# A change to a kernel

A Trainium2 kernel in raw Bass. Each change is traced through the code before it is run; then its result is given, and at the end why.

## The inputs

From the reference program:

~~~python
kernel_name = 'mk_conv_seq_d4_conv_nchw512_r4_0f64cb'
~~~

The reference program's inputs, by name, type and shape:

~~~text
x: float32 [8, 128, 32, 32]
L0_conv_gn_w: float32 [128]
L0_conv_gn_b: float32 [128]
L0_conv_qkv_w: float32 [384, 128]
L0_conv_qkv_b: float32 [384]
L0_conv_proj_w: float32 [128, 128]
L0_conv_proj_b: float32 [128]
L1_conv_gamma: float32 [128]
L1_conv_beta: float32 [128]
L1_conv_w_qkv: float32 [384, 128]
L1_conv_b_qkv: float32 [384]
L1_conv_w_proj: float32 [128, 128]
L1_conv_b_proj: float32 [128]
L2_conv_gn_gamma: float32 [128]
L2_conv_gn_beta: float32 [128]
L2_conv_wq: float32 [128, 128]
L2_conv_bq: float32 [128]
L2_conv_wk: float32 [128, 128]
L2_conv_bk: float32 [128]
L2_conv_wv: float32 [128, 128]
L2_conv_bv: float32 [128]
L2_conv_wp: float32 [128, 128]
L2_conv_bp: float32 [128]
L3_conv_gamma: float32 [128]
L3_conv_beta: float32 [128]
L3_conv_wq: float32 [128, 128]
L3_conv_bq: float32 [128]
L3_conv_wk: float32 [128, 128]
L3_conv_bk: float32 [128]
L3_conv_wv: float32 [128, 128]
L3_conv_bv: float32 [128]
L3_conv_wo: float32 [128, 128]
L3_conv_bo: float32 [128]
~~~

## The kernel

This version passes the check below. Parts that the changes do not touch are left out, as marked.

~~~python
from contextlib import ExitStack
import concourse.bass as bass
from concourse import mybir
ALU = mybir.AluOpType
ACT = mybir.ActivationFunctionType
# ... lines 6 to 11 stand in the diff
HALF = 512
TILES = T // P
GROUP = 4
HEADS = 8
CH = P // HEADS
QUAD = 4
TERMS = 6
KS = TERMS * CH
KM = KS + 3
W_Q, W_K, W_V, W_GAMMA, W_BETA, W_BQ, W_BK = 0, P, 2 * P, 3 * P, 3 * P + 1, 3 * P + 2, 3 * P + 3
NG = 3 * P + 4
W_P, W_BP = NG, NG + P
NO = P + 1
def set_up_constants(nc, pool, gmat, ident, ready):
    nc.gpsimd.memset(gmat[:, :], 1.0 / GROUP).then_inc(ready, 1)
    pool.wait_ge(ready, 1)
    blocks = gmat[:, :].rearrange("p (g r) -> p g r", r=GROUP)
    nc.gpsimd.affine_select(out=blocks, in_=blocks, compare_op=ALU.is_ge, fill=0.0, base=0,
                            pattern=[[-GROUP, P // GROUP], [0, GROUP]], channel_multiplier=1).then_inc(ready, 1)
    pool.wait_ge(ready, 2)
    nc.gpsimd.affine_select(out=blocks, in_=blocks, compare_op=ALU.is_ge, fill=0.0, base=GROUP - 1,
                            pattern=[[GROUP, P // GROUP], [0, GROUP]], channel_multiplier=-1).then_inc(ready, 1)
    nc.gpsimd.memset(ident[:, :], 0.0).then_inc(ready, 1)
    pool.wait_ge(ready, 4)
    nc.gpsimd.affine_select(out=ident[:, :], in_=ident[:, :], compare_op=ALU.not_equal, fill=1.0, base=0,
                            pattern=[[-1, P]], channel_multiplier=1).then_inc(ready, 1)
class Own:
    def __init__(self, eng, sem):
        self.eng, self.sem, self.n = eng, sem, 0
    def mark(self, instruction):
        instruction.then_inc(self.sem, 1)
        self.n += 1
    def wait(self):
        self.eng.wait_ge(self.sem, self.n)
    def done(self, instruction):
        self.mark(instruction)
        self.wait()
    def drain(self):
        self.eng.sem_inc(self.sem, -self.n)
        self.n = 0
def many_heads(nc, ctx0, x, w, bv, out):
# ... lines 53 to 55 left out
    MH = UNITS // 2
    AVG, MAX1, K0, K1, Q0, Q1, V0, V1, MAX0, O0, O1 = 0, 1, 3, 4, 5, 6, 8, 9, 12, 14, 15
    PAIRS = 2 * B // 2
    CONSTS = 13
    ctx = ExitStack()
    with ctx:
        def sb(name, shape, dt=F32):
            return ctx.enter_context(nc.sbuf_tensor("h_" + name, shape, dt))
        def psum(name, shape):
            return ctx.enter_context(nc.psum_tensor("h_" + name, shape, F32))
        def sem(name):
            return ctx0.enter_context(nc.semaphore("h_" + name))
        qrep = [sb(f"qrep{i}", [P, 2, HEADS, HALF], BF16) for i in range(2)]
        krep = [sb(f"krep{i}", [P, HEADS, T], BF16) for i in range(2)]
        vT = [sb(f"vT{i}", [P, TILES, HEADS, 32]) for i in range(2)]
# ... lines 71 to 73 left out
        x_in = sb("x_in", [P, T])
        x_res = sb("x_res", [P, T])
        wg = sb("wg", [P, NG])
        wo = sb("wo", [P, NO])
        bvb = sb("bvb", [P, P])
        h = sb("h", [P, T])
        full = {"q": sb("qf", [P, T]), "k": sb("kf", [P, T])}
# ... lines 81 to 87 left out
        attn = sb("attn", [P, T])
# ... lines 89 to 99 left out
        co = sb("co", [P, 6])
        exponent = sb("exponent", [P, 1])
        s_ps = [psum(f"s{i}", [P, 2, HALF]) for i in range(2)]
        st_ps = [psum(f"st{i}", [P, HALF]) for i in range(2)]
        pv_ps = psum("pv", [P, HALF])
        misc = psum("misc", [P, HALF])
        misc_bf = misc[:, :].bitcast(BF16)
        consts = sem("consts")
# ... lines 108 to 113 left out
        misc_act = sem("misc_act")
        misc_dve = sem("misc_dve")
        misc_for_act = sem("misc_for_act")
        misc_for_dve = sem("misc_for_dve")
        stats_ready = sem("stats_ready")
        coef_ready = sem("coef_ready")
        scale_ready = sem("scale_ready")
        h_ready = sem("h_ready")
# ... lines 122 to 133 left out
        attn_ready = sem("attn_ready")
        y_ready = sem("y_ready")
        g_in = sem("g_in")
        rep_dma, load_dma, av_dma, den_dma, copy_dma, store_dma = (
            sem(n) for n in ("rep_dma", "load_dma", "av_dma", "den_dma", "copy_dma", "store_dma"))
        act_own, dve_own, pool_own = sem("act_own"), sem("dve_own"), sem("pool_own")
        block = ctx.enter_context(nc.Block())
        @block.sync
        def _(sp):
            def load_g(row, layer):
                sp.dma_start(x_in[:, :], row).then_inc(load_dma, 16)
                sp.dma_start(wg[:, :], w[layer, :, 0:NG]).then_inc(load_dma, 16)
                sp.dma_start(bvb[:, :], bv[layer, :, :].to_broadcast([P, P])).then_inc(load_dma, 16)
# ... lines 147 to 159 left out
            def gather(quad):
                sp.dma_start(den_dram[quad * QUAD:(quad + 1) * QUAD, :], av[quad][CH:P:32, :]).then_inc(av_dma, 16)
                for j in range(QUAD):
                    to = (quad * QUAD + j) * CH
# ... lines 164 to 232 left out
        def _(pool):
# ... lines 234 to 246 left out
            def split(n, which):
                pool.wait_ge(evacuated, n)
                tt, whole, (lead, middle, last) = nc.gpsimd.tensor_tensor, full[which][:, :], (parts[which][:, p, :] for p in range(3))
                own.done(tt(middle, whole, lead, ALU.subtract))
                own.done(tt(rest[:, :], whole, lead, ALU.subtract))
                own.done(tt(last, rest[:, :], middle, ALU.subtract))
                pool.sem_inc(parts_ready, 1)
            def stage_g(u):
                pool.wait_ge(coef_ready, u + 1)
                tt = nc.gpsimd.tensor_tensor
                own.done(tt(co[:, 4:5], co[:, 1:2], exponent[:, :], ALU.pow))
                own.done(tt(co[:, 2:3], co[:, 4:5], wg[:, W_GAMMA:W_GAMMA + 1], ALU.mult))
                own.done(tt(co[:, 5:6], gs[:, 0:1], co[:, 2:3], ALU.mult))
                tt(co[:, 3:4], wg[:, W_BETA:W_BETA + 1], co[:, 5:6], ALU.subtract).then_inc(scale_ready, 1)
                split(2 * u + 1, "k")
                split(2 * u + 2, "q")
            def normalise(n):
                pool.wait_ge(o_in, n)
                nc.gpsimd.tensor_tensor(attn[:, :], num[:, :], rrep[:, :], ALU.mult).then_inc(attn_ready, 1)
# ... lines 266 to 306 left out
            def coefficients(n):
                dve.wait_ge(misc_for_dve, n)
                own.done(nc.vector.tensor_copy(gs[:, :], misc[:, 0:2]))
                dve.sem_inc(misc_dve, 1)
                own.done(nc.vector.scalar_tensor_tensor(out=co[:, 0:1], in0=gs[:, 0:1], scalar=gs[:, 0:1],
                                                        in1=gs[:, 1:2], op0=ALU.mult, op1=ALU.subtract))
                nc.vector.tensor_scalar(co[:, 1:2], co[:, 0:1], -1.0, EPS, ALU.mult, ALU.add).then_inc(coef_ready, 1)
            def values(n, par, c, last=None):
                dve.wait_ge(misc_for_dve, n)
                nc.vector.tensor_tensor(
                    vT[par][:, 4 * c:4 * c + 4, :, 0:CH],
                    misc[:, :].rearrange("p (s h c) -> p s h c", s=4, h=HEADS),
                    bvb[:, :].rearrange("p (a h c) -> p a h c", a=1, h=HEADS).to_broadcast([P, 4, HEADS, CH]),
                    ALU.add).then_inc(misc_dve, 1)
# ... lines 321 to 323 left out
            def output(n, c):
                dve.wait_ge(misc_for_dve, n)
                own.done(nc.vector.scalar_tensor_tensor(
                    out=y[:, c * HALF:(c + 1) * HALF], in0=misc[:, :], scalar=wo[:, P:P + 1],
                    in1=x_res[:, c * HALF:(c + 1) * HALF], op0=ALU.add, op1=ALU.add))
                if c == 0:
                    dve.sem_inc(misc_dve, 1)
                dve.sem_inc(y_ready, 1)
            def maximum(n, unit):
                dve.wait_ge(scores_ready, n + 1)
                reduce = nc.vector.tensor_reduce(nmax[:, unit:unit + 1], s_ps[n % 2][:, :, :], AX.XY, ALU.max, negate=True)
                if unit % MH != MH - 1:
                    reduce.then_inc(max_done, 1)
                else:
                    own.done(reduce)
                    dve.sem_inc(max_done, 1)
                    dve.sem_inc(nmax_ready, 1)
# ... lines 341 to 386 left out
        def _(act):
            own = Own(act, act_own)
            def evacuate(n, which, c, hold=False):
                act.wait_ge(misc_for_act, n)
                bias = wg[:, W_BQ:W_BQ + 1] if which == "q" else wg[:, W_BK:W_BK + 1]
                cols = slice(c * HALF, (c + 1) * HALF)
                own.mark(nc.scalar.activation(full[which][:, cols], misc[:, :], ACT.Identity, bias=bias))
# ... lines 394 to 396 left out
            def normalise(c):
                cols = slice(c * HALF, (c + 1) * HALF)
                nc.scalar.activation(h[:, cols], x_in[:, cols], ACT.Identity, bias=co[:, 3:4],
                                     scale=co[:, 2:3]).then_inc(h_ready, 1)
# ... lines 401 to 403 left out
            def send_max_rows(step, th):
                own.wait()
                act.sem_inc(misc_act, 1)
                par, quad = step // 2 % 2, step % 2
# ... lines 408 to 430 left out
            with act.Fori(0, PAIRS):
                for s in range(4):
                    u, quad = s // 2, s % 2
                    base = 8 * u + 6 * quad
                    order = [MAX1, MAX0] if quad else [MAX1, K0, K1, Q0, Q1, MAX0]
                    for k in range(GROUPS):
                        g = GROUPS * s + k
                        act.wait_ge(pv_done, g + 1)
                        for j in range(QUAD):
                            n = QUAD * g + j
                            act.wait_ge(st_ready, n + 1)
                            nc.scalar.activation(probs[g % 2][:, j, :], st_ps[j % 2][:, :], ACT.Exp,
                                                 scale=1.0 / CH ** 0.5).then_inc(exp_done, 1)
# ... lines 444 to 487 left out
        def _(pe):
            def project(c, column, ready):
                nc.tensor.matmul(misc[:, :], wg[:, column:column + P], h[:, c * HALF:(c + 1) * HALF],
                                 start=True, stop=True).then_inc(ready, 1)
            def project_values(c):
                for n in range(4):
                    t = 4 * c + n
                    last = nc.tensor.matmul(misc[:, n * P:(n + 1) * P], h[:, t * P:(t + 1) * P],
                                            wg[:, W_V:W_V + P], start=True, stop=True)
                last.then_inc(misc_for_dve, 1)
            def project_output(c):
                nc.tensor.matmul(misc[:, :], wo[:, 0:P], attn[:, c * HALF:(c + 1) * HALF],
                                 start=True, stop=True).then_inc(misc_for_dve, 1)
# ... lines 501 to 505 left out
            def row_scores(n, par, quad, unit, halves=(0, 1)):
                th, head, tile = unit // MH, quad * QUAD + unit % MH // (TILES // 2), unit % (TILES // 2)
                for c in halves:
                    last = nc.tensor.matmul(s_ps[n % 2][:, c, :], qrep[par][0:KS, th, head, tile * P:(tile + 1) * P],
# ... lines 510 to 537 left out
            pe.sem_inc(stats_ready, -1)
            pe.sem_inc(misc_dve, -3)
            pe.sem_inc(h_ready, -2)
            pe.sem_inc(misc_act, -4)
# ... lines 542 to 544 left out
            with pe.Fori(0, PAIRS):
                for s in range(4):
                    u, quad = s // 2, s % 2
                    par = u
# ... lines 549 to 552 left out
                    def products(k):
                        g = GROUPS * s + k
                        pe.wait_ge(exp_done, QUAD * (g + 1))
                        if k % TILES == 0:
                            pe.wait_ge(pv_free, 2 * s + k // TILES + 1)
                        for j in range(QUAD):
                            last = nc.tensor.matmul(pv_ps[32 * j:32 * j + 32, :],
                                                    vT[par][:, k % TILES, quad * QUAD + j, :], probs[g % 2][:, j, :],
                                                    start=(k % TILES == 0), stop=(k % TILES == TILES - 1))
                        last.then_inc(pv_done, 1)
                    def in_shared_bank(k):
                        if k == MAX1:
                            if quad == 0:
                                pe.wait_ge(misc_dve, d + 1)
                            pe.wait_ge(nparts_ready, 2 * s + 1)
                            transpose_max(1)
                        elif k == MAX0:
                            if quad == 0:
                                pe.wait_ge(misc_dve, d + 3)
                            else:
                                pe.wait_ge(misc_act, a + 8)
# ... lines 574 to 577 left out
                        elif k == AVG:
                            pe.wait_ge(misc_act, a + 1)
                            pe.wait_ge(stats_ready, u + 1)
                            average()
                        elif k == K0:
                            pe.wait_ge(misc_act, a + 2)
                            pe.wait_ge(h_ready, 2 * (u + 1))
                            project(0, W_K, misc_for_act)
                        elif k == K1:
                            pe.wait_ge(misc_act, a + 3)
                            project(1, W_K, misc_for_act)
                        elif k == Q0:
                            pe.wait_ge(misc_act, a + 4)
                            project(0, W_Q, misc_for_act)
                        elif k == Q1:
                            pe.wait_ge(misc_act, a + 5)
                            project(1, W_Q, misc_for_act)
                        elif k == V0:
                            pe.wait_ge(misc_act, a + 6)
                            project_values(0)
                        elif k == V1:
                            pe.wait_ge(misc_dve, d + 2)
                            project_values(1)
                        elif k == O0:
                            pe.wait_ge(misc_act, a + 7)
                            pe.wait_ge(attn_ready, u + 1)
                            project_output(0)
                        elif k == O1:
                            pe.wait_ge(misc_dve, d + 4)
                            project_output(1)
                    def m_unit(unit, half):
                        if half == 0:
                            pe.wait_ge(max_done, UNITS * s + unit + 1)
                        row_scores(unit, mpar, mquad, unit, (half,))
                    m_unit(0, 0)
                    for k in range(GROUPS):
                        th, st = k // TILES, k % TILES
                        if st == 0:
                            pe.wait_ge(mrow_dma, 16 * (2 * s + th + 1))
                        for j in range(QUAD):
# ... lines 618 to 621 left out
                            nc.tensor.matmul(st_ps[j % 2][:, :], krep[par][0:KM, head, st * P:(st + 1) * P],
                                             qrep[par][0:KM, th, head, :],
# ... lines 624 to 627 left out
                            if j == 1:
                                m_unit(2 * k + 1, 1)
                                in_shared_bank(k)
                            if j == 2 and k >= 1:
                                products(k - 1)
                            if j == 3 and k < GROUPS - 1:
                                m_unit(2 * k + 2, 0)
                    products(GROUPS - 1)
                pe.sem_inc(mrow_dma, -16 * 8)
                pe.sem_inc(rep_ready, -2)
                pe.sem_inc(exp_done, -4 * GROUPS * QUAD)
                pe.sem_inc(max_done, -4 * UNITS)
                pe.sem_inc(pv_free, -8)
                pe.sem_inc(stats_ready, -2)
                pe.sem_inc(misc_act, -16)
                pe.sem_inc(misc_dve, -8)
                pe.sem_inc(h_ready, -4)
                pe.sem_inc(nparts_ready, -8)
                pe.sem_inc(attn_ready, -2)
            pe.wait_ge(mrow_dma, 16)
            pe.wait_ge(misc_act, 1)
            pe.wait_ge(attn_ready, 1)
# ... lines 650 to 663 stand in the diff
            return ctx.enter_context(nc.sbuf_tensor("o_" + name, shape, dt))
        def psum(name, shape):
# ... lines 666 to 681 stand in the diff
        gmat = sb("gmat", [P, P])
        ident_bf = sb("ident_bf", [P, P], BF16)
        ident = sb("ident", [P, P])
        bst = sb("bst", [P, 2, 6])
        mv = sb("mv", [P, 2])
        st2 = sb("st2", [P, 2])
        gs = sb("gs", [P, 2])
        co = sb("co", [P, 6])
        exponent = sb("exponent", [P, 1])
        nmax = sb("nmax", [P, 2])
        bias = sb("bias", [P, 2])
        rsum = sb("rsum", [P, 2])
        rinv = sb("rinv", [P, 2])
        s_ps = [psum(f"s{i}", [P, 2, HALF]) for i in range(2)]
        t_ps = [psum(f"t{i}", [P, HT, P]) for i in range(2)]
# ... lines 697 to 789 stand in the diff
                own.done(nc.vector.bn_aggr(mv[:, :], bst[:, :, :]))
                own.done(nc.vector.tensor_copy(st2[:, 0:1], mv[:, 0:1]))
                nc.vector.scalar_tensor_tensor(out=st2[:, 1:2], in0=mv[:, 0:1], scalar=mv[:, 0:1], in1=mv[:, 1:2],
                                               op0=ALU.mult, op1=ALU.add).then_inc(stats_ready, 1)
            def coefficients(n):
                dve.wait_ge(misc_for_dve, n)
                own.done(nc.vector.tensor_copy(gs[:, :], misc[:, 0:2]))
                dve.sem_inc(misc_dve, 1)
                own.done(nc.vector.scalar_tensor_tensor(out=co[:, 0:1], in0=gs[:, 0:1], scalar=gs[:, 0:1],
                                                        in1=gs[:, 1:2], op0=ALU.mult, op1=ALU.subtract))
# ... lines 800 to 808 stand in the diff
                    out=y[:, c * HALF:(c + 1) * HALF], in0=misc[:, :], scalar=wo[:, P:P + 1],
                    in1=x_res[:, c * HALF:(c + 1) * HALF], op0=ALU.add, op1=ALU.add))
                dve.sem_inc(misc_dve, 1)
                dve.sem_inc(y_ready, 1)
            def maximum(n, tile):
                dve.wait_ge(s_ready, n)
                b = tile % 2
                own.done(nc.vector.tensor_reduce(nmax[:, b:b + 1], s_ps[b][:, :, :], AX.XY, ALU.max, negate=True))
                nc.vector.tensor_scalar(bias[:, b:b + 1], nmax[:, b:b + 1], SCALE, None, ALU.mult).then_inc(bias_ready, 1)
            def divide(n, tile):
                dve.wait_ge(exp_ready, n)
                b = tile % 2
# ... lines 821 to 880 stand in the diff
                nc.scalar.activation(probs[b][:, :], s_ps[b][:, :, :], ACT.Exp, bias=bias[:, b:b + 1], scale=SCALE,
                                     accum_out=rsum[:, b:b + 1]).then_inc(exp_ready, 1)
            def products(n, c):
                act.wait_ge(pv_ready, n)
# ... lines 885 to 979 stand in the diff
                    u, tile = m // TILES, m % TILES
                    a, d = 4 * u, 5 * u
                    def in_shared_bank(slot):
                        if slot == AVG:
                            pe.wait_ge(misc_dve, d + 1)
                            pe.wait_ge(stats_ready, u + 1)
# ... lines 986 to 1044 stand in the diff
            project_output(1)
def layout(inputs):
    import numpy as np
    def column(a):
        return np.asarray(a).reshape(P, 1)
    stack, rows = [], []
    for gamma, beta, qkv_w, qkv_b, proj_w, proj_b in (
        ("L0_conv_gn_w", "L0_conv_gn_b", "L0_conv_qkv_w", "L0_conv_qkv_b", "L0_conv_proj_w", "L0_conv_proj_b"),
        ("L1_conv_gamma", "L1_conv_beta", "L1_conv_w_qkv", "L1_conv_b_qkv", "L1_conv_w_proj", "L1_conv_b_proj"),
    ):
        wqkv = np.asarray(inputs[qkv_w]).reshape(HEADS, 3, CH, P)
        bqkv = np.asarray(inputs[qkv_b]).reshape(HEADS, 3, CH)
        wq, wk = (wqkv[:, n].transpose(2, 1, 0).reshape(P, P) for n in (0, 1))
        wv = wqkv[:, 2].transpose(2, 0, 1).reshape(P, P)
        bq, bk = (bqkv[:, n].transpose(1, 0).reshape(P, 1) for n in (0, 1))
        stack.append(np.concatenate([wq, wk, wv, column(inputs[gamma]), column(inputs[beta]), bq, bk,
                                     np.asarray(inputs[proj_w]).T, column(inputs[proj_b])], axis=1))
# ... lines 1062 to 1067 left out
    ):
        a = [np.asarray(inputs[n]) for n in names]
        stack.append(np.concatenate([m.T if m.ndim == 2 else column(m) for m in a[:-1]], axis=1))
        rows.append(a[-1].reshape(1, P))
    return np.stack(stack), np.stack(rows)
def program(nc, x, w, bv, out):
    with ExitStack() as ctx:
        many_heads(nc, ctx, x, w, bv, out)
        one_head(nc, ctx, w, bv, out)
def kernel(**inputs):
# ... lines 1078 to 1080 left out
    x = np.ascontiguousarray(np.asarray(inputs["x"]).reshape(B, P, T))
    w, bv = layout(inputs)
    arrays = {"x_dram": x, "w_dram": w, "bv_dram": bv}
    nc = bacc.Bacc("TRN2", target_bir_lowering=False, num_devices=1)
    args = [nc.dram_tensor(name, a.shape, F32, kind="ExternalInput").ap() for name, a in arrays.items()]
    out = nc.dram_tensor("out_dram", (B, P, T), F32, kind="ExternalOutput").ap()
# ... lines 1087 to 1089 left out
~~~

## The check

Each version is built for the chip and then run in the instruction-level simulator with its race detector on. The run must end, and the outputs must be finite and agree with the reference within bounds. A version can fail by a data race, a semaphore race, a deadlock, NaN or inf, wrong values, a read of memory that it has not written, or a refusal by the build. The simulator fills memory that was never written with NaN and refuses most reads of bytes that still belong to an earlier tile.

## Change 1, to the kernel above

~~~diff
--- before.py
+++ after.py
@@ -6,6 +6,7 @@
 AX = mybir.AxisListType
 F32 = mybir.dt.float32
 BF16 = mybir.dt.bfloat16
+F32R = mybir.dt.float32r
 P = 128
 T = 1024
 B = 8
@@ -650,14 +651,14 @@
             project_output(0)
             pe.wait_ge(misc_dve, 1)
             project_output(1)
-def one_head(nc, ctx0, w, bv, out, x=None):
+def one_head(nc, ctx0, w, bv, out):
     EPS = 1e-6
     SCALE = float(P) ** -0.5
     HT = TILES // 2
     PAIRS = 2 * B // 2
     BODY = 2 * TILES
-    AVG, O0, K0, K1, Q0, Q1, V0, V1, O1 = (0, 0), (0, 1), (1, 1), (2, 0), (2, 1), (3, 0), (3, 1), (4, 0), (5, 0)
-    x_first = out if x is None else x
+    AVG, O0, K0, K1, Q0, Q1, O1, V0, V1 = (0, 0), (0, 1), (1, 2), (2, 2), (3, 2), (4, 2), (5, 1), (6, 1), (7, 1)
+    HI, LO = 0, 1
     ctx = ExitStack()
     with ctx:
         def sb(name, shape, dt=F32):
@@ -666,16 +667,17 @@
             return ctx.enter_context(nc.psum_tensor("o_" + name, shape, F32))
         def sem(name):
             return ctx0.enter_context(nc.semaphore("o_" + name))
-        q = [sb(f"q{i}", [P, T]) for i in range(2)]
-        k = [sb(f"k{i}", [P, T]) for i in range(2)]
-        vT = [sb(f"vT{i}", [P, TILES, P]) for i in range(2)]
+        q = [sb(f"q{i}", [P, 2, T], F32R) for i in range(2)]
+        k = [sb(f"k{i}", [P, 2, T], F32R) for i in range(2)]
+        vT = [sb(f"vT{i}", [P, 2, TILES, P], F32R) for i in range(2)]
+        full = {"q": sb("qf", [P, T]), "k": sb("kf", [P, T]), "v": sb("vf", [P, T])}
         probs = [sb(f"probs{i}", [P, T]) for i in range(2)]
-        pT = [sb(f"pT{i}", [P, TILES, HALF]) for i in range(2)]
+        pT = [sb(f"pT{i}", [P, 2, TILES, HALF], F32R) for i in range(2)]
         x_in = sb("x_in", [P, T])
         x_res = sb("x_res", [P, T])
-        wg = sb("wg", [P, NG])
+        wg = [sb(f"wg{i}", [P, NG]) for i in range(2)]
+        bvb = [sb(f"bvb{i}", [P, P]) for i in range(2)]
         wo = sb("wo", [P, NO])
-        bvb = sb("bvb", [P, P])
         h = sb("h", [P, T])
         attn = sb("attn", [P, T])
         y = sb("y", [P, T])
@@ -697,93 +699,125 @@
         pv_ps = psum("pv", [P, HALF])
         misc = psum("misc", [P, HALF])
         consts = sem("consts")
+        CONSTS = 10
+        zeros = sem("zeros")
         s_ready = sem("s_ready")
         bias_ready = sem("bias_ready")
         exp_ready = sem("exp_ready")
         p_ready = sem("p_ready")
-        t_for_act = sem("t_for_act")
-        t_for_dve = sem("t_for_dve")
-        pt_act = sem("pt_act")
-        pt_dve = sem("pt_dve")
+        t_ready = sem("t_ready")
+        hi_ready = sem("hi_ready")
+        t_free = sem("t_free")
         pv_ready = sem("pv_ready")
         attn_ready = sem("attn_ready")
         misc_act = sem("misc_act")
         misc_dve = sem("misc_dve")
         misc_for_act = sem("misc_for_act")
         misc_for_dve = sem("misc_for_dve")
+        kq_full = sem("kq_full")
+        v_full = sem("v_full")
+        kq_parts = sem("kq_parts")
+        v_parts = sem("v_parts")
         stats_ready = sem("stats_ready")
         coef_ready = sem("coef_ready")
         scale_ready = sem("scale_ready")
         h_ready = sem("h_ready")
-        loaded = sem("loaded")
+        x_dma = sem("x_dma")
+        w_dma = sem("w_dma")
+        o_dma = sem("o_dma")
+        x_used = sem("x_used")
+        w_used = sem("w_used")
         y_ready = sem("y_ready")
-        load_dma, store_dma = sem("load_dma"), sem("store_dma")
         act_own, dve_own, pool_own = sem("act_own"), sem("dve_own"), sem("pool_own")
         block = ctx.enter_context(nc.Block())
         @block.sync
         def _(sp):
-            def load_g(row, layer):
-                sp.dma_start(x_in[:, :], row).then_inc(load_dma, 16)
-                sp.dma_start(wg[:, :], w[layer, :, 0:NG]).then_inc(load_dma, 16)
-                sp.dma_start(bvb[:, :], bv[layer, :, :].to_broadcast([P, P])).then_inc(load_dma, 16)
-            def landed(n):
-                sp.wait_ge(load_dma, 16 * n)
-                sp.sem_inc(load_dma, -16 * n)
-                sp.sem_inc(loaded, 1)
-            load_g(x_first[0, :, :], 2)
-            landed(3)
-            sp.wait_ge(y_ready, 1)
-            sp.sem_inc(y_ready, -1)
-            load_g(x_first[1, :, :], 2)
-            sp.dma_start(x_res[:, :], x_first[B - 1, :, :]).then_inc(load_dma, 16)
-            landed(4)
+            def load_weights(par, layer):
+                sp.dma_start(wg[par][:, :], w[layer, :, 0:NG]).then_inc(w_dma, 16)
+                sp.dma_start(bvb[par][:, :], bv[layer, :, :].to_broadcast([P, P])).then_inc(w_dma, 16)
+            sp.dma_start(x_in[:, :], out[0, :, :]).then_inc(x_dma, 16)
+            load_weights(0, 2)
+            load_weights(1, 2)
+            sp.dma_start(x_res[:, :], out[B - 1, :, :]).then_inc(o_dma, 48)
+            sp.wait_ge(x_used, 1)
+            sp.sem_inc(x_used, -1)
+            sp.dma_start(x_in[:, :], out[1, :, :]).then_inc(x_dma, 16)
             with sp.Fori(0, PAIRS) as pair:
                 for u in range(2):
                     i = 2 * pair + u
+                    sp.wait_ge(w_used, u + 1)
+                    load_weights(u, ((i + 2) // B + 2) % 4)
+                    sp.wait_ge(x_used, u + 1)
+                    sp.dma_start(x_in[:, :], out[(i + 2) % B, :, :]).then_inc(x_dma, 16)
                     sp.wait_ge(y_ready, 2 * (u + 1))
-                    sp.dma_start(out[(i + B - 1) % B, :, :], y[:, :]).then_inc(store_dma, 16)
-                    load_g(out[(i + 2) % B, :, :], ((i + 2) // B + 2) % 4)
-                    sp.dma_start(x_res[:, :], out[i % B, :, :]).then_inc(load_dma, 16)
-                    sp.dma_start(wo[:, :], w[i // B + 2, :, W_P:W_P + NO]).then_inc(load_dma, 16)
-                    sp.wait_ge(store_dma, 16)
-                    sp.sem_inc(store_dma, -16)
-                    landed(5)
+                    sp.dma_start(out[(i + B - 1) % B, :, :], y[:, :]).then_inc(o_dma, 16)
+                    sp.dma_start(x_res[:, :], out[i % B, :, :]).then_inc(o_dma, 16)
+                    sp.dma_start(wo[:, :], w[i // B + 2, :, W_P:W_P + NO]).then_inc(o_dma, 16)
+                sp.sem_inc(w_used, -2)
+                sp.sem_inc(x_used, -2)
                 sp.sem_inc(y_ready, -4)
             sp.wait_ge(y_ready, 2)
-            sp.dma_start(out[B - 1, :, :], y[:, :]).then_inc(store_dma, 16)
-            sp.wait_ge(store_dma, 16)
+            sp.dma_start(out[B - 1, :, :], y[:, :]).then_inc(o_dma, 16)
+            sp.wait_ge(o_dma, 16)
         @block.gpsimd
         def _(pool):
             own = Own(pool, pool_own)
             set_up_constants(nc, pool, gmat, ident_bf, consts)
             n = 5
-            for part, value in ((exponent[:, :], -0.5), (wo[:, :], 0.0), (attn[:, :], 0.0), (vT[1][:, :, :], 0.0),
-                                (pT[1][:, :, :], 0.0)):
+            for part, value in ((exponent[:, :], -0.5), (wo[:, :], 0.0), (attn[:, :], 0.0), (vT[1][:, :, :, :].bitcast(F32), 0.0)):
                 pool.wait_ge(consts, n)
                 nc.gpsimd.memset(part, value).then_inc(consts, 1)
                 n += 1
             pool.wait_ge(consts, n)
             nc.gpsimd.tensor_scalar(ident[:, :], ident_bf[:, :], 1.0, None, ALU.mult).then_inc(consts, 1)
-            def stage_g(u):
-                pool.wait_ge(coef_ready, u + 1)
+            def coefficients(n, par):
+                pool.wait_ge(w_dma, 32 * n)
+                pool.wait_ge(coef_ready, n)
                 tt = nc.gpsimd.tensor_tensor
                 own.done(tt(co[:, 4:5], co[:, 1:2], exponent[:, :], ALU.pow))
-                own.done(tt(co[:, 2:3], co[:, 4:5], wg[:, W_GAMMA:W_GAMMA + 1], ALU.mult))
+                own.done(tt(co[:, 2:3], co[:, 4:5], wg[par][:, W_GAMMA:W_GAMMA + 1], ALU.mult))
                 own.done(tt(co[:, 5:6], gs[:, 0:1], co[:, 2:3], ALU.mult))
-                tt(co[:, 3:4], wg[:, W_BETA:W_BETA + 1], co[:, 5:6], ALU.subtract).then_inc(scale_ready, 1)
-            stage_g(0)
+                tt(co[:, 3:4], wg[par][:, W_BETA:W_BETA + 1], co[:, 5:6], ALU.subtract).then_inc(scale_ready, 1)
+            def split(source, hi, lo, ready):
+                own.done(nc.gpsimd.tensor_copy(hi, source))
+                nc.gpsimd.tensor_tensor(lo, source, hi.bitcast(F32), ALU.subtract).then_inc(ready, 1)
+            def split_kq(n, operand, name, c):
+                pool.wait_ge(kq_full, n)
+                cols = slice(c * HALF, (c + 1) * HALF)
+                split(full[name][:, cols], operand[:, HI, cols], operand[:, LO, cols], kq_parts)
+            def split_v(n, par, c):
+                pool.wait_ge(v_full, n)
+                tiles = slice(c * HT, (c + 1) * HT)
+                split(full["v"][:, c * HALF:(c + 1) * HALF].rearrange("p (s c) -> p s c", s=HT),
+                      vT[par][:, HI, tiles, :], vT[par][:, LO, tiles, :], v_parts)
+            def stage_g(u, par):
+                coefficients(u + 1, par)
+                split_kq(4 * u + 1, k[par], "k", 0)
+                split_kq(4 * u + 2, k[par], "k", 1)
+                split_kq(4 * u + 3, q[par], "q", 0)
+                split_kq(4 * u + 4, q[par], "q", 1)
+                split_v(2 * u + 1, par, 0)
+                split_v(2 * u + 2, par, 1)
+            pool.wait_ge(w_dma, 64)
+            stage_g(0, 0)
+            pool.sem_inc(w_dma, -32)
             pool.sem_inc(coef_ready, -1)
+            pool.sem_inc(kq_full, -4)
+            pool.sem_inc(v_full, -2)
             own.drain()
             with pool.Fori(0, PAIRS):
-                stage_g(0)
-                stage_g(1)
+                stage_g(0, 1)
+                stage_g(1, 0)
+                pool.sem_inc(w_dma, -64)
                 pool.sem_inc(coef_ready, -2)
+                pool.sem_inc(kq_full, -8)
+                pool.sem_inc(v_full, -4)
                 own.drain()
         @block.vector
         def _(dve):
             own = Own(dve, dve_own)
             def statistics(n):
-                dve.wait_ge(loaded, n)
+                dve.wait_ge(x_dma, 16 * n)
                 for c in range(2):
                     own.mark(nc.vector.bn_stats(bst[:, c, :], x_in[:, c * HALF:(c + 1) * HALF]))
                 own.wait()
@@ -800,9 +834,14 @@
                 nc.vector.tensor_scalar(co[:, 1:2], co[:, 0:1], -1.0, EPS, ALU.mult, ALU.add).then_inc(coef_ready, 1)
             def values(n, par, c):
                 dve.wait_ge(misc_for_dve, n)
-                return nc.vector.tensor_tensor(
-                    vT[par][:, 4 * c:4 * c + 4, :], misc[:, :].rearrange("p (s c) -> p s c", s=4),
-                    bvb[:, :].rearrange("p (a c) -> p a c", a=1).to_broadcast([P, 4, P]), ALU.add)
+                own.done(nc.vector.tensor_tensor(
+                    full["v"][:, c * HALF:(c + 1) * HALF].rearrange("p (s c) -> p s c", s=HT),
+                    misc[:, :].rearrange("p (s c) -> p s c", s=HT),
+                    bvb[par][:, :].rearrange("p (a c) -> p a c", a=1).to_broadcast([P, HT, P]), ALU.add))
+                dve.sem_inc(misc_dve, 1)
+                dve.sem_inc(v_full, 1)
+                if c == 1:
+                    dve.sem_inc(w_used, 1)
             def output(n, c):
                 dve.wait_ge(misc_for_dve, n)
                 own.done(nc.vector.scalar_tensor_tensor(
@@ -821,60 +860,76 @@
                 own.done(nc.vector.reciprocal(rinv[:, b:b + 1], rsum[:, b:b + 1]))
                 nc.vector.tensor_scalar(probs[b][:, :], probs[b][:, :], rinv[:, b:b + 1], None,
                                         ALU.mult).then_inc(p_ready, 1)
+            def rests(m):
+                for bank in range(2):
+                    dve.wait_ge(hi_ready, 2 * m + bank + 1)
+                    to = (slice(None), slice(bank * HT, (bank + 1) * HT), slice(m % HT * P, (m % HT + 1) * P))
+                    pt = pT[m // HT % 2]
+                    nc.vector.tensor_tensor(pt[:, LO, :, :][to], t_ps[bank][:, :, :],
+                                            pt[:, HI, :, :][to].bitcast(F32), ALU.subtract).then_inc(t_free, 1)
+            nc.vector.memset(pT[1][:, HI, :, :].bitcast(F32), 0.0).then_inc(zeros, 1)
+            nc.vector.memset(pT[1][:, LO, :, :].bitcast(F32), 0.0).then_inc(zeros, 1)
             statistics(1)
             coefficients(1)
-            values(2, 0, 0).then_inc(misc_dve, 1)
-            dve.wait_ge(misc_for_dve, 3)
-            own.done(values(3, 0, 1))
-            dve.sem_inc(misc_dve, 1)
-            dve.sem_inc(y_ready, 1)
-            dve.sem_inc(loaded, -1)
-            dve.sem_inc(misc_for_dve, -3)
             maximum(1, 0)
             divide(1, 0)
-            dve.sem_inc(s_ready, -1)
-            dve.sem_inc(exp_ready, -1)
+            maximum(2, 1)
+            divide(2, 1)
+            values(2, 0, 0)
+            values(3, 0, 1)
+            statistics(2)
+            dve.sem_inc(x_dma, -32)
+            dve.sem_inc(misc_for_dve, -3)
+            dve.sem_inc(s_ready, -2)
+            dve.sem_inc(exp_ready, -2)
             own.drain()
             with dve.Fori(0, PAIRS):
                 for m in range(BODY):
                     u, tile = m // TILES, m % TILES
                     base = 5 * u
-                    if tile == 0:
-                        statistics(u + 1)
-                    maximum(m + 1, m + 1)
+                    maximum(m + 1, m + 2)
                     if tile == AVG[0]:
                         coefficients(base + 1)
+                    rests(m)
+                    if tile == O0[0]:
                         output(base + 2, 0)
+                    if tile == O1[0]:
+                        output(base + 3, 1)
                     if tile == V0[0]:
-                        values(base + 3, 1 - u, 0).then_inc(misc_dve, 1)
+                        values(base + 4, 1 - u, 0)
                     if tile == V1[0]:
-                        values(base + 4, 1 - u, 1).then_inc(misc_dve, 1)
-                    if tile == O1[0]:
-                        output(base + 5, 1)
-                    dve.wait_ge(t_for_dve, m + 1)
-                    nc.vector.tensor_copy(pT[m // HT % 2][:, HT:TILES, m % HT * P:(m % HT + 1) * P],
-                                          t_ps[1][:, :, :]).then_inc(pt_dve, 1)
-                    divide(m + 1, m + 1)
-                dve.sem_inc(loaded, -2)
+                        values(base + 5, 1 - u, 1)
+                    divide(m + 1, m + 2)
+                    if tile == TILES - 1:
+                        statistics(u + 1)
+                dve.sem_inc(x_dma, -32)
                 dve.sem_inc(misc_for_dve, -10)
                 dve.sem_inc(s_ready, -BODY)
                 dve.sem_inc(exp_ready, -BODY)
-                dve.sem_inc(t_for_dve, -BODY)
+                dve.sem_inc(hi_ready, -2 * BODY)
                 own.drain()
-            dve.wait_ge(loaded, 1)
-            dve.sem_inc(stats_ready, 1)
             output(1, 0)
             output(2, 1)
         @block.scalar
         def _(act):
+            own = Own(act, act_own)
             def normalise(c):
                 cols = slice(c * HALF, (c + 1) * HALF)
-                nc.scalar.activation(h[:, cols], x_in[:, cols], ACT.Identity, bias=co[:, 3:4],
-                                     scale=co[:, 2:3]).then_inc(h_ready, 1)
-            def evacuate(n, to, c, column):
+                own.mark(nc.scalar.activation(h[:, cols], x_in[:, cols], ACT.Identity, bias=co[:, 3:4],
+                                              scale=co[:, 2:3]))
+            def normalised():
+                normalise(0)
+                normalise(1)
+                own.wait()
+                act.sem_inc(h_ready, 1)
+                act.sem_inc(x_used, 1)
+            def evacuate(n, name, c, par):
                 act.wait_ge(misc_for_act, n)
-                nc.scalar.activation(to[:, c * HALF:(c + 1) * HALF], misc[:, :], ACT.Identity,
-                                     bias=wg[:, column:column + 1]).then_inc(misc_act, 1)
+                column = W_BK if name == "k" else W_BQ
+                own.done(nc.scalar.activation(full[name][:, c * HALF:(c + 1) * HALF], misc[:, :], ACT.Identity,
+                                              bias=wg[par][:, column:column + 1]))
+                act.sem_inc(misc_act, 1)
+                act.sem_inc(kq_full, 1)
             def exponentials(n, tile):
                 act.wait_ge(bias_ready, n)
                 b = tile % 2
@@ -885,95 +940,112 @@
                 nc.scalar.copy(attn[:, c * HALF:(c + 1) * HALF], pv_ps[:, :]).then_inc(attn_ready, 1)
             act.wait_ge(scale_ready, 1)
             act.sem_inc(scale_ready, -1)
-            normalise(0)
-            normalise(1)
-            evacuate(1, k[0], 0, W_BK)
-            evacuate(2, k[0], 1, W_BK)
-            evacuate(3, q[0], 0, W_BQ)
-            evacuate(4, q[0], 1, W_BQ)
+            normalised()
+            evacuate(1, "k", 0, 0)
+            evacuate(2, "k", 1, 0)
+            evacuate(3, "q", 0, 0)
+            evacuate(4, "q", 1, 0)
             act.sem_inc(misc_for_act, -4)
             exponentials(1, 0)
-            act.sem_inc(bias_ready, -1)
-            act.wait_ge(consts, 11)
+            exponentials(2, 1)
+            act.sem_inc(bias_ready, -2)
+            act.wait_ge(consts, CONSTS)
+            own.drain()
             with act.Fori(0, PAIRS):
                 for m in range(BODY):
                     u, tile = m // TILES, m % TILES
                     base = 4 * u
-                    exponentials(m + 1, m + 1)
-                    if tile == K1[0]:
-                        evacuate(base + 2, k[1 - u], 1, W_BK)
-                    if tile == Q1[0]:
-                        evacuate(base + 4, q[1 - u], 1, W_BQ)
-                    if tile % HT == HT - 1:
-                        products(m // HT + 1, 1 if tile < HT else 0)
-                    if tile == K0[0]:
-                        evacuate(base + 1, k[1 - u], 0, W_BK)
-                    if tile == Q0[0]:
-                        evacuate(base + 3, q[1 - u], 0, W_BQ)
-                    act.wait_ge(t_for_act, m + 1)
-                    nc.scalar.copy(pT[m // HT % 2][:, 0:HT, m % HT * P:(m % HT + 1) * P],
-                                   t_ps[0][:, :, :]).then_inc(pt_act, 1)
+                    if tile % HT == 0:
+                        products(m // HT + 1, 0 if tile < HT else 1)
+                    if tile == K0[0] + 1:
+                        evacuate(base + 1, "k", 0, 1 - u)
+                    if tile == K1[0] + 1:
+                        evacuate(base + 2, "k", 1, 1 - u)
+                    if tile == Q0[0] + 1:
+                        evacuate(base + 3, "q", 0, 1 - u)
+                    if tile == Q1[0] + 1:
+                        evacuate(base + 4, "q", 1, 1 - u)
+                    for bank in range(2):
+                        act.wait_ge(t_ready, 2 * m + bank + 1)
+                        nc.scalar.copy(pT[m // HT % 2][:, HI, bank * HT:(bank + 1) * HT, m % HT * P:(m % HT + 1) * P],
+                                       t_ps[bank][:, :, :]).then_inc(hi_ready, 1)
+                    exponentials(m + 1, m + 2)
                     if tile == AVG[0]:
                         act.wait_ge(scale_ready, u + 1)
-                        normalise(0)
-                        normalise(1)
+                        normalised()
                 act.sem_inc(bias_ready, -BODY)
                 act.sem_inc(misc_for_act, -8)
                 act.sem_inc(pv_ready, -4)
-                act.sem_inc(t_for_act, -BODY)
+                act.sem_inc(t_ready, -2 * BODY)
                 act.sem_inc(scale_ready, -2)
-            products(1, 1)
+                own.drain()
+            products(1, 0)
+            products(2, 1)
         @block.tensor
         def _(pe):
-            def project(c, column):
-                nc.tensor.matmul(misc[:, :], wg[:, column:column + P], h[:, c * HALF:(c + 1) * HALF],
+            def project(par, c, column):
+                nc.tensor.matmul(misc[:, :], wg[par][:, column:column + P], h[:, c * HALF:(c + 1) * HALF],
                                  start=True, stop=True).then_inc(misc_for_act, 1)
-            def project_values(c):
+            def project_values(par, c):
                 for n in range(4):
                     t = 4 * c + n
                     last = nc.tensor.matmul(misc[:, n * P:(n + 1) * P], h[:, t * P:(t + 1) * P],
-                                            wg[:, W_V:W_V + P], start=True, stop=True)
+                                            wg[par][:, W_V:W_V + P], start=True, stop=True)
                 last.then_inc(misc_for_dve, 1)
             def project_output(c):
                 nc.tensor.matmul(misc[:, :], wo[:, 0:P], attn[:, c * HALF:(c + 1) * HALF],
                                  start=True, stop=True).then_inc(misc_for_dve, 1)
             def average():
                 nc.tensor.matmul(misc[:, 0:2], gmat[:, :], st2[:, :], start=True, stop=True).then_inc(misc_for_dve, 1)
+            def split_product(to, stationary, moving, start=True, stop=True):
+                pairs = ((HI, HI), (HI, LO), (LO, HI))
+                for n, (a, b) in enumerate(pairs):
+                    last = nc.tensor.matmul(to, stationary(a), moving(b), start=start and n == 0,
+                                            stop=stop and n == len(pairs) - 1)
+                return last
             def scores(par, n):
                 tile = n % TILES
                 for c in range(2):
-                    last = nc.tensor.matmul(s_ps[n % 2][:, c, :], q[par][:, tile * P:(tile + 1) * P],
-                                            k[par][:, c * HALF:(c + 1) * HALF], start=True, stop=True)
+                    last = split_product(s_ps[n % 2][:, c, :],
+                                         lambda part: q[par][:, part, tile * P:(tile + 1) * P],
+                                         lambda part: k[par][:, part, c * HALF:(c + 1) * HALF])
                 last.then_inc(s_ready, 1)
             def products(half, quarter):
                 for st in (2 * quarter, 2 * quarter + 1):
-                    last = nc.tensor.matmul(pv_ps[:, :], vT[half // 2 % 2][:, st, :], pT[half % 2][:, st, :],
-                                            start=(st == 0), stop=(st == TILES - 1))
+                    last = split_product(pv_ps[:, :], lambda part: vT[half // 2 % 2][:, part, st, :],
+                                         lambda part: pT[half % 2][:, part, st, :],
+                                         start=(st == 0), stop=(st == TILES - 1))
                 if quarter == 3:
                     last.then_inc(pv_ready, 1)
-            pe.sem_inc(pt_act, 1)
-            pe.sem_inc(pt_dve, 1)
-            pe.sem_inc(attn_ready, 1)
-            pe.wait_ge(consts, 11)
+            pe.sem_inc(t_free, 2)
+            pe.wait_ge(zeros, 2)
+            pe.wait_ge(consts, CONSTS)
             pe.wait_ge(stats_ready, 1)
             average()
             pe.wait_ge(misc_dve, 1)
-            pe.wait_ge(h_ready, 2)
-            project(0, W_K)
+            pe.wait_ge(h_ready, 1)
+            project(0, 0, W_K)
             pe.wait_ge(misc_act, 1)
-            project(1, W_K)
+            project(0, 1, W_K)
             pe.wait_ge(misc_act, 2)
-            project(0, W_Q)
+            project(0, 0, W_Q)
             pe.wait_ge(misc_act, 3)
-            project(1, W_Q)
+            project(0, 1, W_Q)
+            products(3, 0)
+            products(3, 1)
+            products(3, 2)
+            products(3, 3)
+            pe.wait_ge(kq_parts, 3)
+            scores(0, 0)
+            scores(0, 1)
             pe.wait_ge(misc_act, 4)
-            scores(0, 0)
-            project_values(0)
+            project_values(0, 0)
             pe.wait_ge(misc_dve, 2)
-            project_values(1)
+            project_values(0, 1)
+            pe.sem_inc(kq_parts, -3)
             pe.sem_inc(stats_ready, -1)
             pe.sem_inc(misc_dve, -2)
-            pe.sem_inc(h_ready, -2)
+            pe.sem_inc(h_ready, -1)
             pe.sem_inc(misc_act, -4)
             with pe.Fori(0, PAIRS):
                 for m in range(BODY):
@@ -986,59 +1058,68 @@
                             average()
                         elif slot == O0:
                             pe.wait_ge(misc_dve, d + 2)
+                            pe.wait_ge(o_dma, 48 * (u + 1))
+                            pe.wait_ge(attn_ready, 2 * u + 1)
                             project_output(0)
                         elif slot == K0:
                             pe.wait_ge(misc_dve, d + 3)
-                            pe.wait_ge(h_ready, 2 * (u + 1))
-                            project(0, W_K)
+                            pe.wait_ge(h_ready, u + 1)
+                            project(1 - u, 0, W_K)
                         elif slot == K1:
                             pe.wait_ge(misc_act, a + 1)
-                            project(1, W_K)
+                            project(1 - u, 1, W_K)
                         elif slot == Q0:
                             pe.wait_ge(misc_act, a + 2)
-                            project(0, W_Q)
+                            project(1 - u, 0, W_Q)
                         elif slot == Q1:
                             pe.wait_ge(misc_act, a + 3)
-                            project(1, W_Q)
+                            project(1 - u, 1, W_Q)
+                        elif slot == O1:
+                            pe.wait_ge(misc_act, a + 4)
+                            project_output(1)
                         elif slot == V0:
-                            pe.wait_ge(misc_act, a + 4)
-                            project_values(0)
+                            pe.wait_ge(misc_dve, d + 4)
+                            project_values(1 - u, 0)
                         elif slot == V1:
-                            pe.wait_ge(misc_dve, d + 4)
-                            project_values(1)
-                        elif slot == O1:
                             pe.wait_ge(misc_dve, d + 5)
-                            project_output(1)
-                    scores((m + 1) // TILES % 2, m + 1)
+                            project_values(1 - u, 1)
+                    pe.wait_ge(p_ready, m + 1)
+                    if tile == 2:
+                        pe.wait_ge(kq_parts, a + 1)
+                    if tile == TILES - 2:
+                        pe.wait_ge(kq_parts, a + 4)
+                    scores((m + 2) // TILES % 2, m + 2)
                     in_shared_bank((tile, 0))
-                    if m % HT == 0:
-                        pe.wait_ge(pt_act, m + 1)
-                        pe.wait_ge(pt_dve, m + 1)
-                        pe.wait_ge(attn_ready, m // HT + 1)
-                    products((m // HT + 3) % 4, m % HT)
-                    in_shared_bank((tile, 1))
-                    pe.wait_ge(p_ready, m + 1)
-                    for bank, taken in ((0, pt_act), (1, pt_dve)):
-                        pe.wait_ge(taken, m + 1)
+                    for bank in range(2):
+                        pe.wait_ge(t_free, 2 * m + bank + 1)
                         for n in range(HT):
                             st = bank * HT + n
                             last = nc.tensor.transpose(t_ps[bank][:, n, :], probs[m % 2][:, st * P:(st + 1) * P], ident[:, :])
-                        last.then_inc(t_for_dve if bank else t_for_act, 1)
-                pe.sem_inc(pt_act, -BODY)
-                pe.sem_inc(pt_dve, -BODY)
+                        last.then_inc(t_ready, 1)
+                    in_shared_bank((tile, 1))
+                    if m % HT == 0:
+                        pe.wait_ge(attn_ready, m // HT + 1)
+                    if tile == HT:
+                        pe.wait_ge(v_parts, 2 * (u + 1))
+                    products((m // HT + 3) % 4, m % HT)
+                    in_shared_bank((tile, 2))
+                pe.sem_inc(t_free, -2 * BODY)
                 pe.sem_inc(attn_ready, -4)
+                pe.sem_inc(o_dma, -96)
                 pe.sem_inc(p_ready, -BODY)
+                pe.sem_inc(kq_parts, -8)
+                pe.sem_inc(v_parts, -4)
                 pe.sem_inc(stats_ready, -2)
                 pe.sem_inc(misc_dve, -10)
                 pe.sem_inc(misc_act, -8)
-                pe.sem_inc(h_ready, -4)
-            pe.wait_ge(pt_act, 1)
-            pe.wait_ge(pt_dve, 1)
+                pe.sem_inc(h_ready, -2)
+            pe.wait_ge(t_free, 2)
             pe.wait_ge(attn_ready, 1)
             for quarter in range(4):
                 products(3, quarter)
             pe.wait_ge(misc_dve, 1)
-            pe.wait_ge(stats_ready, 1)
+            pe.wait_ge(o_dma, 48)
+            pe.sem_inc(o_dma, -48)
             project_output(0)
             pe.wait_ge(misc_dve, 2)
             pe.wait_ge(attn_ready, 2)
~~~

### Trace

1. The diff, hunk by hunk.
- `F32R` is added.
- `one_head` loses `x`; the slot table becomes AVG, O0, K0, K1, Q0, Q1, O1, V0, V1.
- `q`, `k`, `vT`, `pT` become hi/lo F32R pairs; `full`, two `wg` and two `bvb` appear.
- Semaphores: `zeros`, `t_ready`, `hi_ready`, `t_free`, `kq_*`, `v_*`, `x_dma`, `w_dma`, `o_dma`, `x_used`, `w_used`.
- Sync: no `landed`; loads are gated by use counts.
- Pool: fewer constants; the splits move here.
- Vector: `rests`, scores two tiles ahead, statistics at tile 7.
- Scalar: hi copies of both `t_ps` banks.
- Tensor: `split_product`, new waits and new per-loop clears.

2. Space. KiB per partition: q 16, k 16, vT 16, full 12, probs 8, pT 64, five [P,T] buffers 20, and the small buffers about 6. That is about 158 of 208. PSUM: `s_ps` 4 banks, `t_ps` 2, `pv` 1, `misc` 1, so 8. Both fit.

3. Constants. `set_up_constants` gives 5, four memsets give 9, `ident` gives 10, and `CONSTS = 10`. `pT[1]` is zeroed by Vector (`zeros` 2), which PE awaits before `products(3, ...)`. `vT[1]` is zeroed under `consts`. Both operands of the first products are written.

4. Operand legality. Pool touches only SBUF, in the splits `full`, `q`, `k`, `vT`. `rests` takes one PSUM input, `t_ps`, and one SBUF input, within the Trainium skill's limit of one PSUM tensor input for VectorE. PSUM outputs stay fp32 matmuls. The F32R halves are written through F32R views, and the zeros through `.bitcast(F32)`; zero is the same in both. The Trainium skill does not say more on rounding.

5. Transposes. `t_free` starts at 2 and PE waits `2 * m + bank + 1`. m=0: 1 and 2 are met. m=1 bank 0: 3, after `rests(0)` bank 0. m=4: bank 1 needs 10, so all eight rests of m=0..3 are done before `products(0, 0)` reads `pT[0]`. m=15: up to 32; after -32 the residual is 2 once everything is finished, which the tail's `t_free, 2` requires. Scalar reads a bank after `t_ready`, Vector after `hi_ready`, PE after `t_free`, so no two engines share that bank. Closed.

6. Is `pT` overwritten too early? At m=8 Scalar writes `pT[0]` after `t_ready` of m=8. PE issued the m=7 products before those transposes, and the TensorE page has matmuls complete in program order. Closed.

7. Scores two ahead. PE at m waits `p_ready, m + 1`; the prologue gives 2. `scores(..., m + 2)` writes `s_ps[m % 2]`, whose exponential fed that division. `exponentials(m + 1, m + 2)` overwrites `probs[m % 2]` only after both hi copies of m, hence after the transposes. Closed.

8. `kq_parts`. The prologue waits 3 and takes 3; q half 1 leaves 1. Tile 2 of u=0 waits 1, the tile where q columns 512 on begin. Tile 6 waits 4, giving k0, k1 and q0 of the next sample. u=1: 5 and 8; then -8, with residual 1 again. `full["q"]` half 1 is rewritten after Q1 at tile 4, later than the tile 2 wait. Closed.

9. `v_parts`. Prologue 2; waits 2 at m=4 and 4 at m=12; -4. `full["v"]` is rewritten from tile 6, after those waits. `vT[1]` is last read at m=3 and rewritten after m=6. `vT[0]` is last read at m=11 and rewritten after m=14. Closed.

10. The `misc` bank. `misc_dve` keeps residual 1 after the prologue. AVG waits 1, O0 2, K0 3, V0 4, V1 5, the next AVG 6. K1, Q0, Q1 and O1 wait `misc_act` 1 to 4. Vector's `misc_for_dve` order is coefficients, output 0, output 1, values 0, values 1, the same as PE's order. Last u: 10 and 8, equal to the clears. Closed.

11. `pv` and `attn`. The prologue product gives `pv_ready` 1, so Scalar at m=0 copies half 0 and `attn_ready` becomes 1. PE waits 1, 2, 3, 4 at m=0, 4, 8, 12. O0 waits `2 * u + 1`; O1 at tile 5 follows the tile 4 wait. The tail handles halves 2 and 3. Closed.

12. Deadlock at tile 0. PE: scores, AVG, transposes, O0. Vector: maximum, coefficients, rests, output 0. Scalar: `products`, hi copies, exponentials, `scale_ready`. O0 needs coefficients, which precede rests; rests need hi copies, which need transposes that precede O0. Tile 5: Scalar evacuates Q1, projected at tile 4, then O1. No cycle.

13. `o_dma`. The first load adds 48. Each u then adds 16 three times after `y_ready, 2 * (u + 1)`. PE waits 48 and 96 and clears 96. The next group cannot start before output 1, which follows that PE wait, so one group is in flight. The tail takes 48, then Sync awaits 16 for the last store. Closed.

14. `x_dma` and DRAM. `x_in` is reloaded after `x_used`; statistics preceded that. `out[(i + 2) % B]` was stored five trips earlier, and PE has awaited that store. Closed. Whether the last store of `many_heads` has landed stands in left-out lines.

15. `w_dma`. The prologue waits 64 and then clears 32, so 32 stands for `wg[1]`. In the loop Sync loads `wg[0]` at `w_used` 1 and `wg[1]` at `w_used` 2. Pool's `stage_g(1, 0)` waits 64. Could increments of the second load stand in for the first? `w_used` 2 comes from `values` at tile 7 of u=0; nothing there awaits the `wg[0]` load. The DMA page warns that two DMAs in flight on one semaphore can satisfy a count early, and that completion is not FIFO.

16. Size of that exposure. The `wg[0]` load goes out as u=0 begins, and eight tiles of work precede `w_used` 2. In the run 64 is reached before the second load is issued. The second trip's `w_dma, 32` is alike: `wg[1]` is issued at the start of u=1 and the next load goes out after tile 7. Only a detector that counts every unordered increment would object. This does not close by proof; in a simulated timeline it is met by the intended load.

17. Weighing. All counts balance over first, middle and last trips; space and operands fit. The riskiest access is Pool's read of `wg[par]` under `pool.wait_ge(w_dma, 32 * n)`, held by the eight-tile gap rather than by a wait. That leaves a possible semaphore race as the one real doubt. The forecast is a pass, with C as the alternative.

Verdict before the run: it passes the check (chance of passing: 62 in 100).

### Result

The version failed with a semaphore race.

~~~text
SemaphoreRace: Pool (I-3501) waits for semaphore $163 o_w_dma >= 64, which can be met by SP (I-3294) (incremented it to 80), SP (I-3299) (incremented it to 64) and also by SP (I-3349) (incremented it to 80), SP (I-3354) (incremented it to 96): on hardware the wait may pass after either.
~~~

## Trying a fix

Step 15 found it: at Pool's `o_w_dma >= 64`, SP I-3294 and I-3299 fill to 80 and 64, while I-3349 and I-3354, reaching 80 and 96, belong to an unordered load. Each buffer needs its own count, cleared before `scale_ready`, on which the next `w_used` depends.

~~~diff
--- before.py
+++ after.py
@@ -724,5 +724,5 @@
         h_ready = sem("h_ready")
         x_dma = sem("x_dma")
-        w_dma = sem("w_dma")
+        w_dma = [sem(f"w_dma{i}") for i in range(2)]
         o_dma = sem("o_dma")
         x_used = sem("x_used")
@@ -734,6 +734,6 @@
         def _(sp):
             def load_weights(par, layer):
-                sp.dma_start(wg[par][:, :], w[layer, :, 0:NG]).then_inc(w_dma, 16)
-                sp.dma_start(bvb[par][:, :], bv[layer, :, :].to_broadcast([P, P])).then_inc(w_dma, 16)
+                sp.dma_start(wg[par][:, :], w[layer, :, 0:NG]).then_inc(w_dma[par], 16)
+                sp.dma_start(bvb[par][:, :], bv[layer, :, :].to_broadcast([P, P])).then_inc(w_dma[par], 16)
             sp.dma_start(x_in[:, :], out[0, :, :]).then_inc(x_dma, 16)
             load_weights(0, 2)
@@ -772,5 +772,6 @@
             nc.gpsimd.tensor_scalar(ident[:, :], ident_bf[:, :], 1.0, None, ALU.mult).then_inc(consts, 1)
             def coefficients(n, par):
-                pool.wait_ge(w_dma, 32 * n)
+                pool.wait_ge(w_dma[par], 32)
+                pool.sem_inc(w_dma[par], -32)
                 pool.wait_ge(coef_ready, n)
                 tt = nc.gpsimd.tensor_tensor
@@ -799,7 +800,5 @@
                 split_v(2 * u + 1, par, 0)
                 split_v(2 * u + 2, par, 1)
-            pool.wait_ge(w_dma, 64)
             stage_g(0, 0)
-            pool.sem_inc(w_dma, -32)
             pool.sem_inc(coef_ready, -1)
             pool.sem_inc(kq_full, -4)
@@ -809,9 +808,9 @@
                 stage_g(0, 1)
                 stage_g(1, 0)
-                pool.sem_inc(w_dma, -64)
                 pool.sem_inc(coef_ready, -2)
                 pool.sem_inc(kq_full, -8)
                 pool.sem_inc(v_full, -4)
                 own.drain()
+            pool.wait_ge(w_dma[1], 32)
         @block.vector
         def _(dve):
~~~

Each count now receives one load's two increments of 16, is awaited at 32 and returns to 0. A reload of that buffer follows `w_used`, hence the projections, `h_ready`, `scale_ready` and the clear. The last `wg[1]` load is awaited after the loop. One semaphore more is small against the 256 on the core, of which some are reserved. `x_dma` and `o_dma` loads follow the preceding waits. A value fault or a race hidden behind the first message is the remaining risk. Chance of passing: 83 in 100.

The patched version passed the check.

The run confirms that separate counts close the race; no chip ran the patched version. It cures the fault and keeps both slots and the early loads. "Each buffer needs its own count" is too strict: to order the second load after the first has landed would also close the race. "cleared before `scale_ready`" is not a need either: the wait of 32 already precedes it, and by the code a clear at the end of Pool's trip would serve. The wait after Pool's loop guards no later read and adds order this fault did not need; no run tested it alone.

## Why change 1 failed

The rule that decides, for a semaphore that DMAs raise: an increment that a `>=` wait did not count must be ordered after the wait, or after the increments that it counted. At Pool's second wait of a trip the load of slot 1 was ordered after neither. The message names the two loads, and the DMA page's one semaphore per in-flight slot is one way to meet the rule. Before the change, `landed(5)` awaited all five transfers before the next loads were issued.

On a chip Pool could read stale `wg[0]`. The page records such stale reads for a shared semaphore, but here about eight tiles separate the loads, so actual harm is not run.

The trace in hindsight. Step 15 reached the right wait and the right missing edge: "nothing there awaits the `wg[0]` load". Step 16 then discounted it, with "In the run 64 is reached before the second load is issued", and step 17 kept it only as a doubt. That let one timeline decide. The check lists a semaphore race as a failure, and the message objects that "on hardware the wait may pass after either", so an absent ordering edge decides, whatever the gap. Step 16's "Only a detector that counts every unordered increment would object" described the check itself.

Step 15's 32 need not be the count when the loop's first load lands. `dve.sem_inc(w_used, 1)` in the prologue's second `values` can start the load before Pool finishes `split_v` and clears, which fits the message's 80 for I-3294. Step 14's "five trips earlier" means five samples; each Fori trip handles two.

To carry over. When loads into two buffers share one DMA semaphore, check that the second load is issued after the wait on the first or after the first has landed, that the wait takes the total of both, or that each buffer has its own semaphore. A long time gap between the loads is not such an order.
